# A change to a kernel

A Trainium2 kernel in raw Bass. Each change is traced through the code before it is run; then its result is given, and at the end why.

## The inputs

From the reference program:

~~~python
kernel_name = 'mk_seq_preln_d1_jaxref_r4_335a24'
~~~

The reference program's inputs, by name, type and shape:

~~~text
L0_attn_x: float32 [8, 1024, 256]
L0_attn_ln_g: float32 [256]
L0_attn_ln_b: float32 [256]
L0_attn_W_in: float32 [1024, 256]
L0_attn_conv_w: float32 [512, 4]
L0_attn_conv_b: float32 [512]
L0_attn_W_xp: float32 [48, 512]
L0_attn_W_dt: float32 [512, 16]
L0_attn_b_dt: float32 [512]
L0_attn_A_log: float32 [512, 16]
L0_attn_D: float32 [512]
L0_attn_W_out: float32 [256, 512]
L0_ffn_router_w: float32 [256, 8]
L0_ffn_router_b: float32 [8]
L0_ffn_we_gate: float32 [8, 256, 256]
L0_ffn_we_up: float32 [8, 256, 256]
L0_ffn_we_down: float32 [8, 256, 256]
~~~

## The kernel

This version passes the check below. Parts that the changes do not touch are left out, as marked.

~~~python
from contextlib import ExitStack
import numpy as np
import concourse.bass as bass
from concourse import mybir
F32 = mybir.dt.float32
U32 = mybir.dt.uint32
ALU = mybir.AluOpType
ACT = mybir.ActivationFunctionType
AX_X = mybir.AxisListType.X
P = 128
BATCH, SEQ, DM = 8, 1024, 256
DI, NS, TAPS, RANK = 512, 16, 4, 16
NE = 8
T = 512
NQ = BATCH * SEQ // T
QT = T // P
DC = DM // P
CC = DI // P
R = 4
G = NS // R
J = P // 32
UN = CC * G
EPS = 1e-5
CAP = NQ * T + P
ZERO_PAGE = NE * CAP
ROWS = ZERO_PAGE + P
RW = DM + 2
NOWHERE = 4.0 * NQ * T
LAST = 3 * NE - 2
NTH = 16
FIRST = -UN - 7
SCATTER = 8
LG, PL, WT = 2, 13, 3
NX, NY = 7, 2
LATE_FROM = UN * NQ + 1
TILE_AT = [17, 20, 22, 24, 26, 28, 29, 31]
TAIL_AT = 9
# ... lines 38 to 42 left out
        self.tiles = before.tiles + before.nk if before else 0
# ... lines 44 to 54 left out
ALL = []
for q in range(NQ):
    ALL.append(Batch(q, ALL[-1] if ALL else None))
TILES = 2 * QT * NQ + NE - 1
assert ALL[-1].tiles + ALL[-1].nk == TILES
NT, NK = QT * NQ, LAST
BEGINS = {}
# ... lines 62 to 65 left out
TOTAL_SLOTS = ALL[-1].at[-1] + 9
OWN = ALL[-1].tiles
NEW_ROWS = 15
def scattered(s):
    return [(g.q, k, t) for g in ALL for (k, t), at in g.scatter.items() if at == s]
def tiles_in(s, late=None):
    return [BEGINS[s]] if s in BEGINS and late in (None, s >= LATE_FROM) else []
MAKES = {(-21, 2): ["X0"], (-20, 1): ["X1"], (-20, 3): ["U0"], (-19, 4): ["U1"], (-17, 1): ["W0"], (-17, 2): ["W1"],
# ... lines 74 to 77 left out
TAKES = {(-20, 0): ["X0"], (-20, 2): ["X1"], (-19, 2): ["U0"], (-18, 0): ["U1"], (-17, 1): ["W0"], (-16, 1): ["W1"],
# ... lines 79 to 93 left out
def listed(table, first, s, place):
    return [(q, k) for q in range(NQ) for k in (table if q > 0 else first).get((s - UN * q, place), [])]
def pieces(s, at, first):
    return [(q, c) for q in range(NQ) for c in range(CC) if s == UN * q + (at if q > 0 else first)[c]]
def ahead(s, n, second):
    return [q for q in range(NQ) if s == (second if q == 1 else UN * (q - 2) + n)]
def made_in(s, place):
    return listed(MAKES, MAKES0, s, place)
def taken_in(s, place):
    return listed(TAKES, TAKES0, s, place)
TURNED, DOWN = [], []
# ... lines 105 to 109 left out
RESULTS_BEFORE = [sum(d[0] < s for d in DOWN) for s, _ in TURNED]
TOKENS_BEFORE = [n for _, n in DOWN]
TOKENS_WITH = [sum(t[0] <= s for t in TURNED) for s, _ in DOWN]
LATE = len(TURNED)
RING = [item for s in range(FIRST, TOTAL_SLOTS) for place in range(5) for item in made_in(s, place)]
MADE = {item: k + 1 for k, item in enumerate(RING)}
TAKEN = {item: k + 1 for k, item in enumerate(RING)}
FIVE = sum(q == 0 and name[0] in "XUWPZ" or name == "D0" and q == 0 for q, name in RING)
assert all(q == 0 for q, _ in RING[:FIVE])
BANK = {item: k % 5 if k < FIVE else 0 for k, item in enumerate(RING)}
BEFORE = {}
for k, item in enumerate(RING):
    BEFORE[item] = next((o for o in reversed(RING[max(0, k - 5):k]) if BANK[o] == BANK[item]), None)
MADE_ALL, TAKEN_ALL = {}, {}
# ... lines 124 to 126 left out
def mamba_moe(nc, x, w_in, w_xp, w_dt, w_out, w_moe, chan, a_log, ln_gb, r_w, r_b, consts, out):
    with ExitStack() as ctx:
        def sb(name, shape, dt=F32):
            return ctx.enter_context(nc.sbuf_tensor(name, shape, dt))
        def ps(name, shape):
            return ctx.enter_context(nc.psum_tensor(name, shape, F32))
        def sem(name):
            return ctx.enter_context(nc.semaphore(name))
        arena = sb("arena", [P, 5 * 2048 - 1018 + 14336])
        def lies(at, *shape):
            n, names = int(np.prod(shape)), "abcd"[:len(shape)]
            flat = arena[:, at:at + n]
            if len(shape) == 1:
                return flat
            return flat.rearrange(f"p ({' '.join(names)}) -> p {' '.join(names)}", **dict(zip(names[1:], shape[1:])))
# ... lines 142 to 149 left out
        REPS = 9222
# ... lines 151 to 164 left out
        before = const_s[:, P + 32:2 * P + 32]
# ... lines 166 to 168 left out
        AT = 2 * P + 32 + 2 * NE
# ... lines 170 to 217 left out
        te_pad = sb("te_pad", [P, NE], U32)
        turn = sb("turn", [P, LAST], U32)
        xt = sb("xt", [P, NX, RW])
        xT = sb("xT", [P, 2, DC, P])
        yt = sb("yt", [P, NY, DM])
        FREE = 6 * DM * NE
        xt_own = lies(FREE, NEW_ROWS, RW)
        past2 = lies(FREE + NEW_ROWS * RW, LAST, NE + 2)
        turnf = lies(FREE + NEW_ROWS * RW + LAST * (NE + 2), LAST)
        yt_own = lies(REPS + 4 * J * T, LAST, DM)
        assert FREE + NEW_ROWS * RW + LAST * (NE + 3) <= REPS + 4 * J * T and LAST * DM <= 3 * J * T
        th = sb("th", [P, 2, DC, P])
        hT = sb("hT", [P, 2, DC, P])
# ... lines 231 to 237 left out
        bc_d = nc.dram_tensor("bc_d", (2 * NS, T), F32, kind="Internal").ap()
        dt_d = nc.dram_tensor("dt_d", (2, 2, CC, P, T), F32, kind="Internal").ap()
        sorted_x = nc.dram_tensor("sorted_x", (ROWS, RW), F32, kind="Internal").ap()
# ... lines 241 to 287 left out
        s_gap = sem("s_gap")
        s_ge = sem("s_ge")
        s_w12 = sem("s_w12")
        s_hot = sem("s_hot")
        s_place = sem("s_place")
        s_pos = sem("s_pos")
        s_past = sem("s_past")
        s_te = sem("s_te")
        s_sct = [[sem(f"s_sct{k}{i}") for i in range(2)] for k in range(2)]
        s_swap = sem("s_swap")
        s_xt = [sem(f"s_xt{i}") for i in range(NX)]
        s_wall = sem("s_wall")
        s_turn = sem("s_turn")
        s_th = sem("s_th")
        s_last = sem("s_last")
        s_wgu = [sem(f"s_wgu{i}") for i in range(2)]
        s_wdn = [sem(f"s_wdn{i}") for i in range(2)]
        s_ta = sem("s_ta")
        s_tg = sem("s_tg")
        s_td = sem("s_td")
        s_xv = sem("s_xv")
        s_yv = sem("s_yv")
        s_tanh = sem("s_tanh")
        s_ga = sem("s_ga")
        s_h = sem("s_h")
        s_add = sem("s_add")
        s_order = sem("s_order")
        s_token = sem("s_token")
        s_none = sem("s_none")
        s_state = sem("s_state")
        s_pad = sem("s_pad")
        s_tables = sem("s_tables")
        s_zero = sem("s_zero")
        x_v = x.rearrange("b (h i p) d -> (b h) p i d", h=SEQ // T, p=P)
        out_v = out.rearrange("b (h i p) d -> (b h) p i d", h=SEQ // T, p=P)
        out_rows = out.rearrange("b s d -> (b s) d")
        def wait(eng, s, value):
            if value > 0:
                eng.wait_ge(s, value)
        def rows_of(v):
            k = v - OWN
            return xt[:, v % NX, :] if k < 0 else xt_own[:, k, :] if k < NEW_ROWS else xt[:, k - NEW_ROWS, :]
        def result_of(v):
            return yt[:, v % NY, :] if v < OWN else yt_own[:, v - OWN, :]
        def by_parity(v):
            return 16 * (v // 2 + 1)
        def late_pg(v):
            return p_g[:, :, :].rearrange("p f t -> p (f t)") if v % 2 == 0 else yps[:, :]
        def gate(g, v):
            return late_pg(v)[:, 0:DM].rearrange("p (c t) -> p c t", t=P) if v >= LATE else p_g[:, 0:DC, :]
        def up(g, v):
            return late_pg(v)[:, DM:2 * DM].rearrange("p (c t) -> p c t", t=P) if v >= LATE else p_g[:, DC:2 * DC, :]
        def scattered_all(eng, k, q):
            eng.wait_ge(s_sct[k][q % 2], 16 * QT * (q // 2 + 1))
        def bank(q, name):
            k = BANK[q, name]
            return dA[:, k - 1, :] if k > 0 else ring[:, :]
        block = ctx.enter_context(nc.Block())
        @block.sync
        def _(sp):
# ... lines 348 to 355 left out
            def load_x(q):
                wait(sp, s_x2w, 16 * (q - 2))
                wait(sp, s_xf, q - 2)
                sp.dma_start(xs[:, q % 3], x_v[q]).then_inc(s_x[q % 3], 16)
            def store_bc(q):
                wait(sp, s_ract, TAKEN[q, "P0"])
                for g in range(G):
                    wait(sp, s_b[g], 64 * q)
                    wait(sp, s_c[g], 64 * q)
                sp.dma_start(bc_d, xd[RANK:RANK + 2 * NS, :]).then_inc(s_bcw, 16)
            def load_b(q, g):
                wait(sp, s_bcw, 16 * q + 16)
                wait(sp, s_dbu, UN * q - G + g + 1)
                for r in range(R):
                    src = bc_d[R * g + r:R * g + r + 1, :].to_broadcast([32, T])
                    sp.dma_start(b_bc[32 * r:32 * r + 32, g, :], src).then_inc(s_b[g], 16)
            def load_c(q, g):
                used = UN * q - G + g + 1
                wait(sp, s_bcw, 16 * q + 16)
                wait(sp, s_m2, used)
                wait(sp, s_hp, used)
                if q % 2 == 1:
                    sp.wait_ge(s_last, UN * (q // 2) + UN - G + g + 1)
                for r in range(R):
                    src = bc_d[NS + R * g + r:NS + R * g + r + 1, :].to_broadcast([32, T])
                    sp.dma_start(c_bc[32 * r:32 * r + 32, g, :], src).then_inc(s_c[g], 16)
            def store_dt(q, c):
                wait(sp, s_rdt[c % 2], 64 * (2 * (q - 2) + c // 2 + 1))
                wait(sp, s_rdtu[c % 2], 64 * (2 * (q - 2) + c // 2 + 1))
                sp.wait_ge(s_dt, CC * q + c + 1)
                for k, src in enumerate((dtb, dtub)):
                    sp.dma_start(dt_d[q % 2, k, c], src[:, c % 2, :]).then_inc(s_dtw[c % 2], 16)
            def load_rep(q, c, part):
                used = G * (CC * q + c - 1)
                sp.wait_ge(s_dtw[c % 2], 32 * (2 * q + c // 2 + 1))
                wait(sp, s_exp, J * used)
                wait(sp, s_dbu, used)
                for k, (dst, s) in enumerate(((rep_dt, s_rdt), (rep_dtu, s_rdtu))):
                    src = dt_d[q % 2, k, c].rearrange("(j d) t -> d j t", j=J)
                    for r in part:
                        sp.dma_start(dst[32 * r:32 * r + 32, c % 2], src).then_inc(s[c % 2], 16)
            def store_x2(q):
                wait(sp, s_ract, TAKEN_ALL[q, "O"])
                sp.dma_start(out_v[q], xs[:, q % 3]).then_inc(s_x2w, 16)
            def tile_row(eng, g, k):
                return eng.value_load(tb[0:1, g.b, k:k + 1], min_val=0, max_val=ZERO_PAGE)
            def load_tile(g, k):
                v = g.tiles + k
                if k == 0:
                    scattered_all(sp, 0, g.q)
                    scattered_all(sp, 1, g.q)
                    sp.wait_ge(s_te, g.q + 1)
                    if g.q == NQ - 1:
                        sp.wait_ge(s_zero, 16 * (NE + 1))
                if v < OWN:
                    wait(sp, s_add, 16 * (v - NX + 1))
                elif k == 0:
                    sp.wait_ge(s_dbu, UN * NQ)
                    sp.wait_ge(s_exp, J * UN * NQ)
                elif k == NEW_ROWS:
                    sp.wait_ge(s_add, 16 * OWN)
                if v >= OWN:
                    sp.wait_ge(s_xt[v % NX], 16 * (v // NX))
                at = tile_row(sp, g, k)
                sp.dma_start(rows_of(v), sorted_x[bass.ds(at, P), :]).then_inc(s_xt[v % NX], 16)
            chosen = {}
            def load_expert(g, k):
                v = g.tiles + k
                sp.wait_ge(s_te, g.q + 1)
                e = chosen[v] = sp.value_load(te[0:1, g.b, k:k + 1], min_val=0, max_val=NE - 1)
                wait(sp, s_tg, v - 1)
                sp.dma_start(w_e[:, v % 2, 0:DC * 2 * DM],
                             w_moe[bass.ds(e, 1), :, 0:DC * 2 * DM].rearrange("a p n -> p (a n)")).then_inc(s_wgu[v % 2], 16)
            def load_down(g, k):
                v = g.tiles + k
                e = chosen.pop(v)
                wait(sp, s_td, v - 1)
                sp.dma_start(w_e[:, v % 2, DC * 2 * DM:DC * 3 * DM],
                             w_moe[bass.ds(e, 1), :, DC * 2 * DM:DC * 3 * DM].rearrange("a p n -> p (a n)")).then_inc(s_wdn[v % 2], 16)
            def no_tokens(e):
                sp.wait_ge(s_none, 2)
                if e < NE:
                    sp.wait_ge(s_pad, 1)
                    at = sp.value_load(te_pad[0:1, e:e + 1], min_val=0, max_val=ZERO_PAGE - T - P)
                    dst, n = sorted_x[bass.ds(at, T + P), :].rearrange("(k p) d -> p k d", p=P), (T + P) // P
                else:
                    dst, n = sorted_x[ZERO_PAGE:ROWS, :].rearrange("(k p) d -> p k d", p=P), 1
                sp.dma_start(dst, nothing.unsqueeze(1).to_broadcast([P, n, RW])).then_inc(s_zero, 16)
            def load_late(e):
                if e < 4:
                    sp.wait_ge(s_ring, max(MADE_ALL[NQ - 1, kind] for kind in "ZW"))
                elif e < 6:
                    sp.wait_ge(s_ring, MADE_ALL[NQ - 1, "D"])
                    sp.wait_ge(s_bcw, 16 * NQ)
                    for i in range(2):
                        sp.wait_ge(s_dtw[i], 64 * NQ)
                else:
                    sp.wait_ge(s_exp, J * (UN * NQ - G))
                    sp.wait_ge(s_dbu, UN * NQ - G)
                sp.dma_start(arena[:, 6 * DM * e:6 * DM * (e + 1)], w_moe[e]).then_inc(s_wall, 16)
            sp.wait_ge(s_init, 9)
            sp.wait_ge(s_w2, 96)
            for s in range(FIRST, TOTAL_SLOTS):
# ... lines 459 to 493 left out
                if q == NQ - 1:
                    for e, at in enumerate((11, 11, 12, 12, 13, 13, 14, 14, 15)):
                        if n == at:
                            no_tokens(e)
            sp.wait_ge(s_add, 16 * TILES)
            sp.wait_ge(s_x2w, 16 * NQ)
        @block.tensor
        def _(pe):
            pe.wait_ge(s_w, 80)
            pe.wait_ge(s_init, 9)
            def transpose_x(q, c):
                pe.wait_ge(s_xn, q + 1)
                for i in range(QT):
                    last = pe.transpose(bank(q, f"X{c}")[:, i * P:(i + 1) * P], xn[:, i, c * P:(c + 1) * P], ident)
                last.then_inc(s_ring, 1)
            def in_proj(q, ch):
                name = f"U{ch}" if ch < CC else f"Z{ch - CC}"
                pe.wait_ge(s_ract, TAKEN_ALL[q, "X"])
                for c in range(DC):
                    last = pe.matmul(bank(q, name), w_in_s[:, c, ch * P:(ch + 1) * P], xnT[:, c, :], start=c == 0, stop=c == DC - 1)
                last.then_inc(s_ring, 1)
            def conv(q, c):
                if q == 0:
                    pe.wait_ge(s_diag, (TAPS + 1) * (c + 1))
                pe.wait_ge(s_ract, TAKEN[q, f"U{c}"])
                for k in range(TAPS):
                    last = pe.matmul(bank(q, f"W{c}"), d_conv[:, c, k, :], ubuf[:, c % 2, k:k + T], start=k == 0, stop=k == TAPS - 1)
                last.then_inc(s_ring, 1)
            def x_proj(q):
                if q == 0:
                    pe.wait_ge(s_w2, 96)
                pe.wait_ge(s_uc, q + 1)
                for c in range(CC):
                    last = pe.matmul(bank(q, "P0")[0:RANK + 2 * NS, :], w_xp_s[:, c, :], uc[:, q % 2, c, :], start=c == 0, stop=c == CC - 1)
                last.then_inc(s_ring, 1)
            def dt_proj(q, c):
                pe.wait_ge(s_ract, TAKEN[q, "P0"])
                pe.matmul(bank(q, f"D{c}"), w_dt_s[:, c * P:(c + 1) * P], xd[:], start=True, stop=True).then_inc(s_ring, 1)
            def out_proj(q, a):
                pe.wait_ge(s_yg, CC * (q + 1))
                pe.wait_ge(s_xs, q + 1)
                for i in range(2 * a, 2 * a + 2):
                    for c in range(CC):
                        pe.matmul(ring[:, i % 2 * DM:i % 2 * DM + DM], sz[:, q % 2, c, i * P:(i + 1) * P],
                                  w_out_s[:, c, :], start=c == 0, stop=False)
                    last = pe.matmul(ring[:, i % 2 * DM:i % 2 * DM + DM], ident, xs[:, q % 3, i, :], start=False, stop=True)
                last.then_inc(s_ring, 1)
            def transpose_xf(q, c):
                pe.wait_ge(s_xf, q + 1)
                for i in range(QT):
                    last = pe.transpose(ring[:, i * P:(i + 1) * P], xf[:, q % 2, i, c * P:(c + 1) * P], ident)
                last.then_inc(s_ring, 1)
            def router(q):
                pe.wait_ge(s_ract, TAKEN_ALL[q, "F"])
                pe.matmul(ring[:, 0:QT * NE].rearrange("p (i e) -> p i e", e=NE), const_s[0:1, 2 * P + 32 + NE:2 * P + 33 + NE].to_broadcast([1, P]),
                          rb_s[0:1, :].unsqueeze(1).to_broadcast([1, QT, NE]), start=True, stop=False, skip_group_check=True)
                for i in range(QT):
                    for c in range(DC):
                        last = pe.matmul(ring[:, i * NE:(i + 1) * NE], xfT[:, c, i * P:(i + 1) * P], rw_s[:, c, :],
                                         start=False, stop=c == DC - 1, skip_group_check=True)
                last.then_inc(s_ring, 1)
            def ranks(q):
# ... lines 556 to 559 left out
                rows = ring[:, 0:(n + 2) * NE].rearrange("p (i e) -> p i e", e=NE)
                pe.matmul(rows[:, 0:n + 1], ident, r5[:, n:n + 1, :].to_broadcast([P, n + 1, NE]), start=True, stop=False, skip_group_check=True)
                pe.matmul(rows[:, n + 1:n + 2], ident, r5[:, n + 1:n + 2, :], start=False, stop=False, skip_group_check=True)
                for k in range(2):
                    pe.matmul(rows[:, 0:n], before, hot[:, k, 0:n, :], start=False, stop=False, skip_group_check=True)
                    for i in range(n):
                        later = n + 1 - i
                        last = pe.matmul(rows[:, i + 1:n + 2], ones, hot[:, k, i:i + 1, :].to_broadcast([P, later, NE]),
                                         start=False, stop=k == 1 and i == n - 1, skip_group_check=True)
                last.then_inc(s_ring, 1)
            def make(item):
                last = BEFORE[item]
                if last:
                    pe.wait_ge(s_ract, TAKEN[last])
                q, kind, c = item[0], item[1][0], int(item[1][1])
                if kind == "X":
                    transpose_x(q, c)
                if kind == "U":
                    in_proj(q, c)
                if kind == "Z":
                    in_proj(q, CC + c)
                if kind == "W":
                    conv(q, c)
                if kind == "P":
                    x_proj(q)
                if kind == "D":
                    dt_proj(q, c)
                if kind == "O":
                    out_proj(q, c)
                if kind == "F":
                    transpose_xf(q, c)
                if kind == "R":
                    router(q)
                if kind == "K":
                    ranks(q)
            def weigh(u):
# ... lines 596 to 599 left out
                if g == 0:
                    wait(pe, s_yg, CC * q + c)
                    pe.matmul(yps[:], d_skip[:, c, :], uc[:, q % 2, c, :], start=True, stop=False, skip_group_check=True)
                pe.wait_ge(s_m2, u + 1)
                pe.wait_ge(s_hp, u + 1)
                for j in range(J):
                    last = pe.matmul(yps[32 * j:32 * j + 32, :], sumsel, hs[:, u % 3, j, :],
                                     start=False, stop=g == G - 1, skip_group_check=True)
                last.then_inc(s_ymm, 1)
            def down(g, k):
                v = g.tiles + k
                pe.wait_ge(s_h, v + 1)
                pe.wait_ge(s_wdn[v % 2], by_parity(v))
                wait(pe, s_yv, v)
                wait(pe, s_xv, TOKENS_BEFORE[v])
                for c in range(DC):
                    col = DC * 2 * DM + c * DM
                    last = pe.matmul(p_a[:, DM:2 * DM], hT[:, v % 2, c, :], w_e[:, v % 2, col:col + DM], start=c == 0, stop=c == DC - 1)
                last.then_inc(s_td, 1)
            def tile_transpose(g, k):
                v = g.tiles + k
                pe.wait_ge(s_xt[v % NX], 16 * (v // NX + 1))
                wait(pe, s_xv, v)
                wait(pe, s_yv, RESULTS_BEFORE[v])
                for c in range(DC):
                    last = pe.transpose(p_a[:, c * P:(c + 1) * P], xt[:, v % NX, c * P:(c + 1) * P], ident)
                last.then_inc(s_ta, 1)
            def gate_up(g, k):
                v = g.tiles + k
                pe.wait_ge(s_xv, v + 1)
                pe.wait_ge(s_wgu[v % 2], by_parity(v))
                wait(pe, s_h, v)
                for f in range(4):
                    for c in range(DC):
                        col = c * 2 * DM + f * P
                        last = pe.matmul(p_g[:, f, :], w_e[:, v % 2, col:col + P], xT[:, v % 2, c, :], start=c == 0, stop=c == DC - 1)
                last.then_inc(s_tg, 1)
            def late_transpose(g, k):
                v = g.tiles + k
                pe.wait_ge(s_xt[v % NX], 16 * (v // NX + 1))
                if v == LATE:
                    pe.wait_ge(s_m2, UN * NQ)
                    pe.wait_ge(s_h3, UN * NQ)
                wait(pe, s_xv, v - 1)
                for c in range(DC):
                    last = pe.transpose(dA[:, 2 + v % 2, c * P:(c + 1) * P], rows_of(v)[:, c * P:(c + 1) * P], ident)
                last.then_inc(s_ta, 1)
            expert = {}
            def late_gate_up(g, k):
                v = g.tiles + k
                pe.wait_ge(s_te, g.q + 1)
                e = expert[v] = pe.value_load(te[0:1, g.b, k:k + 1], min_val=0, max_val=NE - 1)
                pe.wait_ge(s_xv, v + 1)
                if v == LATE:
# ... lines 654 to 660 left out
            def late_turn(g, k):
                v = g.tiles + k
                pe.wait_ge(s_h, v + 1)
                wait(pe, s_th, v - LATE - 1)
                for c in range(DC):
                    last = pe.transpose(dA[:, v % 2, c * P:(c + 1) * P], hT[:, v % 2, c, :], ident)
                last.then_inc(s_turn, 1)
            def late_down(g, k):
                v = g.tiles + k
                pe.wait_ge(s_th, v - LATE + 1)
                wait(pe, s_yv, v)
                e = expert.pop(v)
                for c in range(DC):
                    last = pe.matmul(p_a[:, DM:2 * DM], hT2[:, v % 2, c, :], arena[:, bass.ds(e * (6 * DM) + (4 + c) * DM, DM)],
                                     start=c == 0, stop=c == DC - 1)
                last.then_inc(s_td, 1)
            for s in range(FIRST, TOTAL_SLOTS):
                for g, k in tiles_in(s - 3, False):
                    down(g, k)
                for g, k in tiles_in(s - 4, True):
                    late_down(g, k)
                for g, k in tiles_in(s - 3, True):
                    late_turn(g, k)
                for item in made_in(s, 0):
                    make(item)
                if 0 < s <= UN * NQ:
                    weigh(s - 1)
                for g, k in tiles_in(s - 1, False):
                    gate_up(g, k)
                for g, k in tiles_in(s - 1, True):
                    late_gate_up(g, k)
                for item in made_in(s, 1):
                    make(item)
                for g, k in tiles_in(s, False):
                    tile_transpose(g, k)
                for g, k in tiles_in(s, True):
                    late_transpose(g, k)
                for item in made_in(s, 2):
                    make(item)
                for item in made_in(s, 3):
                    make(item)
                for item in made_in(s, 4):
                    make(item)
            pe.wait_ge(s_order, 3)
            pe.wait_ge(s_add, pe.value_load(turn[0:1, 5:6], min_val=16 * OWN, max_val=16 * TILES))
        @block.scalar
        def _(act):
            act.wait_ge(s_w, 80)
            act.wait_ge(s_init, 9)
            def decay_rates():
                act.wait_ge(s_w2, 96)
                act.activation(a_s[:], a_s[:], ACT.Exp).then_inc(s_a, 1)
                act.wait_ge(s_a, 1)
                act.activation(a_s[:], a_s[:], ACT.Copy, scale=-1.0).then_inc(s_a, 1)
                act.wait_ge(s_a, 2)
            def diagonals(c):
                for k in range(TAPS):
                    act.activation(d_conv[:, c, k, :], ident, ACT.Copy, scale=chan_s[:, c, k:k + 1]).then_inc(s_diag, 1)
                act.activation(d_skip[:, c, :], ident, ACT.Copy, scale=chan_s[:, c, TAPS + 2:TAPS + 3]).then_inc(s_diag, 1)
            def totals(q):
                act.wait_ge(s_x[q % 3], 16 * (q // 3 + 1))
                wait(act, s_rs[0], q)
                free(0, q)
                for i in range(QT):
                    last = act.activation(xn[:, i, :], xs[:, q % 3, i, :], ACT.Copy, scale=-1.0 / DM, accum_out=rst[:, 0, i, 11:12])
                last.then_inc(s_tot, 1)
            def free(k, q):
                if k == 0:
                    if q > 0:
                        act.wait_ge(s_ring, MADE_ALL[q - 1, "X"])
                    if q >= 3:
                        act.wait_ge(s_ring, MADE[q - 3, "R0"])
                elif q >= 2:
                    act.wait_ge(s_ring, MADE_ALL[q - 2, "F"])
                    scattered_all(act, 0, q - 2)
                    scattered_all(act, 1, q - 2)
            def squares(k, q):
                if k == 0:
                    act.wait_ge(s_tot, q + 1)
                else:
                    act.wait_ge(s_mean, q + 1)
                    wait(act, s_rs[k], q)
                unread = xn if k == 0 else xf[:, q % 2]
                free(k, q)
                for i in range(QT):
                    last = act.activation(unread[:, i, 0:DM], xs[:, q % 3, i, :], ACT.Square, bias=rst[:, k, i, 11:12], accum_out=square[:, k, i:i + 1])
                last.then_inc(s_sq[k], 1)
            def norm_x(q):
                act.wait_ge(s_rs[0], q + 1)
                for i in range(QT):
                    last = act.activation(xn[:, i, :], xs[:, q % 3, i, :], ACT.Identity, scale=rst[:, 0, i, 5:6], bias=rst[:, 0, i, 7:8])
                last.then_inc(s_xn, 1)
                act.wait_ge(s_xn, q + 1)
                for i in range(QT):
                    last = act.activation(xs[:, q % 3, i, :], xs[:, q % 3, i, :], ACT.Identity, scale=rst[:, 0, i, 8:9], bias=rst[:, 0, i, 6:7])
                last.then_inc(s_xs, 1)
            def norm_x2(q):
                act.wait_ge(s_rs[1], q + 1)
                for i in range(QT):
                    last = act.activation(xf[:, q % 2, i, 0:DM], xs[:, q % 3, i, :], ACT.Identity, scale=rst[:, 1, i, 1:2], bias=rst[:, 1, i, 3:4])
                last.then_inc(s_xf, 1)
                act.wait_ge(s_tables, 5)
                act.activation(xf[:, q % 2, :, DM + 1].bitcast(U32), token[:, QT * q:QT * q + QT], ACT.Copy).then_inc(s_token, 1)
            def take_u(q, c):
                v = CC * q + c
                if v >= 2:
                    act.wait_ge(s_ring, MADE[(v - 2) // CC, f"W{(v - 2) % CC}"])
                head = zero3[:] if q % 2 == 0 else halo[:, c, :]
                act.activation(ubuf[:, c % 2, 0:TAPS - 1], head, ACT.Copy).then_inc(s_halo, 1)
                act.wait_ge(s_halo, v + 1)
                if q % 2 == 0:
                    act.activation(halo[:, c, :], bank(q, f"U{c}")[:, T - TAPS + 1:T], ACT.Copy)
                act.activation(ubuf[:, c % 2, TAPS - 1:], bank(q, f"U{c}"), ACT.Copy).then_inc(s_ract, 1)
            def take_conv(q, c):
                wait(act, s_yg, CC * (q - 2) + c + 1)
                act.activation(uc[:, q % 2, c, :], bank(q, f"W{c}"), ACT.Identity, bias=chan_s[:, c, TAPS:TAPS + 1]).then_inc(s_ract, 1)
            def take_z(q, c):
                if q >= 2:
                    act.wait_ge(s_ring, MADE_ALL[q - 2, "O"])
                act.activation(sz[:, q % 2, c, :], bank(q, f"Z{c}"), ACT.Copy).then_inc(s_ract, 1)
            def take_xd(q):
                wait(act, s_bcw, 16 * q)
                n = RANK + 2 * NS
                act.activation(xd[0:n, :], bank(q, "P0")[0:n, :], ACT.Copy).then_inc(s_ract, 1)
            def take_dt(q, c):
                wait(act, s_dtw[c % 2], 32 * (2 * q + c // 2))
                act.activation(dtub[:, c % 2, :], bank(q, f"D{c}"), ACT.Abs, bias=chan_s[:, c, TAPS + 1:TAPS + 2])
                act.activation(dtb[:, c % 2, :], bank(q, f"D{c}"), ACT.Relu, bias=chan_s[:, c, TAPS + 1:TAPS + 2]).then_inc(s_ract, 1)
            def exp_abs(q, c):
                v = CC * q + c
                act.wait_ge(s_ract, TAKEN[q, f"D{c}"])
                act.activation(dtub[:, c % 2, :], dtub[:, c % 2, :], ACT.Exp, scale=-1.0).then_inc(s_e, 1)
                act.wait_ge(s_e, v + 1)
                wait(act, s_sub, v)
                act.activation(t_s[:], dtub[:, c % 2, :], ACT.Identity, bias=1.0).then_inc(s_one, 1)
                act.wait_ge(s_one, v + 1)
                act.activation(t_s[:], t_s[:], ACT.Identity, bias=1.0, scale=-1.0).then_inc(s_s, 1)
            def log_one(q, c):
                act.wait_ge(s_t, CC * q + c + 1)
                act.activation(dtub[:, c % 2, :], dtub[:, c % 2, :], ACT.Ln, bias=1.0).then_inc(s_l, 1)
            def silu_u(q):
                act.wait_ge(s_ract, TAKEN_ALL[q, "W"])
                act.activation(uc[:, q % 2], uc[:, q % 2], ACT.Silu).then_inc(s_uc, 1)
            def silu_z(q):
                act.wait_ge(s_ract, TAKEN_ALL[q, "Z"])
                act.activation(sz[:, q % 2], sz[:, q % 2], ACT.Silu).then_inc(s_sz, 1)
# ... lines 807 to 849 left out
            def decay(u, j):
                q, n = u // UN, u % UN
                c = n // G
                act.wait_ge(s_rdt[c % 2], 64 * (2 * q + c // 2 + 1))
                if u == 0:
                    act.wait_ge(s_ract, TAKEN[RING[FIVE - 1]])
                wait(act, s_m01 if j < 2 else s_m2 if j == 2 else s_h3, u)
                if u > 0 and (u - 1) // UN % 2 == 0 and j != 3:
                    act.wait_ge(s_carry01 if j < 2 else s_carry2, UN * ((u - 1) // UN // 2) + (u - 1) % UN + 1)
                act.activation(dA[:, j, :], rep_dt[:, c % 2, j, :], ACT.Exp, scale=a_s[:, n, j:j + 1]).then_inc(s_exp, 1)
            def keep01(u):
                act.wait_ge(s_m01, u + 1)
                act.activation(carry[:, u % UN, 0:2], dA[:, 0:2, T - 1], ACT.Copy).then_inc(s_carry01, 1)
            def keep2(u):
                act.wait_ge(s_m2, u + 1)
                act.activation(carry[:, u % UN, 2:3], dA[:, 2, T - 1:T], ACT.Copy).then_inc(s_carry2, 1)
            def keep3(u):
                q, n = u // UN, u % UN
                count = UN * (q // 2) + n + 1
                act.wait_ge(s_h3, u + 1)
                act.activation(carry[:, n, 3:4], hs[:, u % 3, 3, T - 1:T], ACT.Copy).then_inc(s_carry3, 1)
                act.wait_ge(s_carry3, count)
                act.wait_ge(s_c[n % G], 64 * (q + 1))
                act.activation(hs[:, u % 3, 3, T - 1:T], carry[:, n, 3:4], ACT.Copy, scale=c_bc[:, n % G, T - 1:T]).then_inc(s_last, 1)
            def gap_exp(q):
                act.wait_ge(s_gap, q + 1)
                act.activation(gap[:, :, 1], gap[:, :, 0], ACT.Exp).then_inc(s_ge, 1)
            def second_weight(q):
                act.wait_ge(s_w12, WT * (q + 1))
                scattered_all(act, 0, q)
                act.activation(xf[:, q % 2, :, DM], wv[:, 1], ACT.Copy).then_inc(s_swap, 1)
            def take_xt(g, k):
                v = g.tiles + k
                act.wait_ge(s_ta, v + 1)
                wait(act, s_tg, v - 1)
                src = dA[:, 2 + v % 2, 0:DM] if v >= LATE else p_a[:, 0:DM]
                act.activation(xT[:, v % 2], src.rearrange("p (c t) -> p c t", t=P), ACT.Copy).then_inc(s_xv, 1)
            def take_y(g, k):
                v = g.tiles + k
                act.wait_ge(s_td, v + 1)
                if v < LATE:
                    wait(act, s_ta, TOKENS_WITH[v])
                if v < OWN:
                    wait(act, s_add, 16 * (v - NY + 1))
                elif k == 0:
                    act.wait_ge(s_ymm, UN * NQ)
                act.activation(result_of(v), p_a[:, DM:2 * DM], ACT.Copy, scale=rows_of(v)[:, DM:DM + 1]).then_inc(s_yv, 1)
            def late_take(g, k):
                v = g.tiles + k
                act.wait_ge(s_turn, v - LATE + 1)
                wait(act, s_td, v - 1)
                act.activation(hT2[:, v % 2], dA[:, v % 2, 0:DM].rearrange("p (c t) -> p c t", t=P), ACT.Copy).then_inc(s_th, 1)
            def tanh(g, k):
                v = g.tiles + k
                act.wait_ge(s_tg, v + 1)
                wait(act, s_h, v - 1)
                act.activation(th[:, v % 2], gate(g, v), ACT.Tanh, scale=0.5).then_inc(s_tanh, 1)
            diagonals(0)
            for s in range(FIRST, TOTAL_SLOTS):
# ... lines 909 to 947 left out
                for item in taken_in(s, 4):
                    take(item)
                for g, k in tiles_in(s):
                    take_xt(g, k)
                if 0 <= s + 1 < UN * NQ:
                    decay(s + 1, 2)
                if 0 <= s < UN * NQ and q % 2 == 0:
                    keep3(s)
                for g, k in tiles_in(s - 1):
                    tanh(g, k)
                if n == 3 and 0 <= q - 1 < NQ:
                    norm_x2(q - 1)
                if s in (FIRST + 3, FIRST + 4, FIRST + 5):
# ... lines 961 to 964 left out
        def _(dve):
            def tables():
                dve.wait_ge(s_w, 80)
                dve.tensor_reduce(lane[:, 0:1], before, AX_X, ALU.add).then_inc(s_tables, 1)
                dve.tensor_scalar(r5[:, QT, :], iota, float(CAP), None, ALU.mult).then_inc(s_tables, 1)
                dve.tensor_scalar(r5[:, QT + 1, :], iota, 0.0, None, ALU.mult).then_inc(s_tables, 1)
                dve.wait_ge(s_tables, 1)
                dve.tensor_scalar(lane[:, 1:2], lane[:, 0:1], -1.0, float(P - 1), ALU.mult, ALU.add).then_inc(s_tables, 1)
                dve.wait_ge(s_tables, 4)
                dve.tensor_scalar(token[:], rows_k, lane[:, 1:2], None, ALU.add).then_inc(s_tables, 1)
                dve.tensor_scalar(past[:, :, NE + 1], rows_k[:, 0:LAST], 1.0, None, ALU.mult).then_inc(s_tables, 1)
            def scan(u, j):
                q, n = u // UN, u % UN
                first = q % 2 == 0
                init = 0.0 if first else carry[:, n, j:j + 1]
                out_ap = hs[:, u % 3, j, :] if j == 3 else dA[:, j, :]
                dve.wait_ge(s_exp, J * u + (1, 2, 4, 3)[j])
                dve.wait_ge(s_dbu, u + 1)
                if not first:
                    dve.wait_ge((s_carry01, s_carry01, s_carry2, s_carry3)[j], UN * (q // 2) + n + 1)
                return dve.tensor_tensor_scan(out_ap, dA[:, j, :], hs[:, u % 3, j, :], init, ALU.mult, ALU.add)
            def unit_first(u):
                q, n = u // UN, u % UN
                g = n % G
                scan(u, 0)
                scan(u, 1).then_inc(s_scan, 1)
                dve.wait_ge(s_scan, 2 * u + 1)
                dve.wait_ge(s_c[g], 64 * (q + 1))
                dve.tensor_tensor(hs[:, u % 3, 0:2], dA[:, 0:2], c_bc[:, g, :].unsqueeze(1).to_broadcast([P, 2, T]),
                                  ALU.mult).then_inc(s_m01, 1)
            def unit_third(u):
                scan(u, 3).then_inc(s_h3, 1)
            def unit_second(u):
                scan(u, 2).then_inc(s_scan, 1)
            def unit_last(u):
                q, n = u // UN, u % UN
                g = n % G
                dve.wait_ge(s_scan, 2 * u + 2)
                dve.tensor_tensor(hs[:, u % 3, 2], dA[:, 2], c_bc[:, g, :], ALU.mult).then_inc(s_m2, 1)
            def gated(q, c):
                dve.wait_ge(s_ymm, UN * q + G * (c + 1))
                dve.wait_ge(s_sz, q + 1)
                dve.tensor_tensor(sz[:, q % 2, c, :], yps[:], sz[:, q % 2, c, :], ALU.mult).then_inc(s_yg, 1)
            def route(q):
                count = [LG * q]
                def then(ins):
                    ins.then_inc(s_lg, 1)
                    count[0] += 1
                    dve.wait_ge(s_lg, count[0])
# ... lines 1014 to 1024 left out
            def weights(q):
                count = [WT * q]
                def then(ins):
                    ins.then_inc(s_w12, 1)
                    count[0] += 1
                    dve.wait_ge(s_w12, count[0])
                e, w0 = gap[:, :, 1], xf[:, q % 2, :, DM]
                dve.wait_ge(s_ge, q + 1)
                wait(dve, s_swap, q)
                then(dve.tensor_scalar(wv[:, 0], e, 1.0, 2.0, ALU.add, ALU.mult))
                then(dve.reciprocal(w0, wv[:, 0]))
                then(dve.tensor_tensor(wv[:, 1], w0, e, ALU.mult))
            def place(q):
                done = [PL * q]
                def step_of(ins):
                    ins.then_inc(s_place, 1)
                    done[0] += 1
                    return done[0]
# ... lines 1043 to 1046 left out
                dve.wait_ge(s_tables, 6)
                a = step_of(dve.tensor_tensor(row2[:], hot[:], r5[:, 0:QT, :].unsqueeze(1).to_broadcast([P, 2, QT, NE]), ALU.mult))
                b = step_of(dve.tensor_tensor(full[:, :, 1:NTH], r5[:, QT + 1, :].unsqueeze(2).to_broadcast([P, NE, NTH - 1]),
                                              rows_k[:, 0 if last else 1:NTH - 1 if last else NTH].unsqueeze(1).to_broadcast([P, NE, NTH - 1]),
# ... lines 1051 to 1060 left out
                dve.wait_ge(s_place, c)
                e = step_of(dve.tensor_tensor_scan(upto[:], ones_e.to_broadcast([P, NE + 1]), count_e[:], 0.0, ALU.mult, ALU.add))
                dve.wait_ge(s_place, e)
                f = step_of(dve.tensor_tensor(past[:, 0:nk, 0:NE + 1], upto[:].unsqueeze(1).to_broadcast([P, nk, NE + 1]),
                                              iota_k[:, 0:nk].unsqueeze(2).to_broadcast([P, nk, NE + 1]), ALU.is_le))
                g5 = step_of(dve.scalar_tensor_tensor(base[:, 1:NE + 1], upto[:, 0:NE], -float(P), head[:], ALU.mult, ALU.add))
                h = step_of(dve.tensor_scalar(some[:], upto[:], float(nk), None, ALU.min))
                dve.wait_ge(s_place, g5)
                i = step_of(dve.tensor_tensor(step[:, 0:NE + 1], base[:, 1:NE + 2], base[:, 0:NE + 1], ALU.subtract))
                dve.wait_ge(s_place, f)
                dve.tensor_reduce(tef[:, 0:nk], past[:, 0:nk, 1:NE], AX_X, ALU.add).then_inc(s_past, 1)
                dve.wait_ge(s_place, h)
                j = step_of(dve.tensor_tensor(taken[:], some[:, 1:NE + 1], some[:, 0:NE], ALU.subtract))
                dve.wait_ge(s_place, i)
                dve.wait_ge(s_past, q + 1)
                starts = past2 if last else past
                if last:
                    dve.wait_ge(s_dbu, UN * NQ)
                    dve.wait_ge(s_exp, J * UN * NQ)
                k = step_of(dve.tensor_tensor(starts[:, 0:nk], past[:, 0:nk], step[:].unsqueeze(1).to_broadcast([P, nk, NE + 2]), ALU.mult))
                dve.wait_ge(s_place, j)
                dve.scalar_tensor_tensor(r5[:, QT + 1, :], taken[:], -float(P), r5[:, QT + 1, :], ALU.mult, ALU.add).then_inc(s_state, 1)
                dve.tensor_copy(te[:, g.b, 0:nk], tef[:, 0:nk])
                dve.wait_ge(s_place, k)
                m = step_of(dve.tensor_reduce(tbf[:, 0:nk], starts[:, 0:nk], AX_X, ALU.add))
                dve.wait_ge(s_place, m)
                dve.tensor_scalar(tb[:, g.b, 0:nk], tbf[:, 0:nk], float(ZERO_PAGE), None, ALU.min).then_inc(s_te, 1)
                assert done[0] == PL * (q + 1)
                if last:
                    dve.tensor_tensor(past[:, :, 1:NE + 1], past[:, :, 1:NE + 1],
                                      count_e[:, 1:NE + 1].unsqueeze(1).to_broadcast([P, LAST, NE]), ALU.mult).then_inc(s_order, 1)
                    dve.wait_ge(s_order, 1)
                    dve.tensor_reduce(turnf, past[:, :, 1:NE + 1], AX_X, ALU.add).then_inc(s_order, 1)
                    dve.wait_ge(s_order, 2)
                    dve.tensor_scalar(turn[:], turnf, 16.0, 16.0 * OWN, ALU.mult, ALU.add).then_inc(s_order, 1)
            def activate(g, k):
                v = g.tiles + k
                dve.wait_ge(s_tanh, v + 1)
                dve.scalar_tensor_tensor(th[:, v % 2], th[:, v % 2], 1.0, gate(g, v), ALU.add, ALU.mult).then_inc(s_ga, 1)
                dve.wait_ge(s_ga, v + 1)
                if v < LATE + 2:
                    wait(dve, s_td, v - 1)
                else:
                    dve.wait_ge(s_turn, v - LATE - 1)
                dve.tensor_tensor(hT[:, v % 2], th[:, v % 2], up(g, v), ALU.mult).then_inc(s_h, 1)
            for s in range(FIRST, TOTAL_SLOTS):
                q, n = s // UN, s % UN
                unit = 0 <= s < UN * NQ
                tail = 0 <= q - 1 < NQ
                if unit:
                    unit_first(s)
                if unit:
                    unit_third(s)
                for p in range(NQ):
                    if s == UN * (p + 1) + 8:
                        weights(p)
                        place(p)
                if unit:
                    unit_second(s)
                for g, k in tiles_in(s - 2):
                    activate(g, k)
                if unit:
                    unit_last(s)
                if unit and n in (4, 8, 12):
                    gated(q, n // G - 1)
                if tail and n == 0:
                    gated(q - 1, CC - 1)
                if n == 6 and tail:
                    route(q - 1)
                if s == FIRST + 4:
                    tables()
        @block.gpsimd
        def _(pool):
            pool.memset(base[:, 0:1], 0.0).then_inc(s_init, 1)
            pool.memset(base[:, NE + 1:NE + 2], float(ZERO_PAGE)).then_inc(s_init, 1)
            pool.memset(step[:, NE + 1:NE + 2], 1.0).then_inc(s_init, 1)
            pool.memset(count_e[:, 0:1], 0.0).then_inc(s_init, 1)
            pool.memset(xd[:], 0.0).then_inc(s_init, 1)
            pool.memset(nhalf[:], -0.5).then_inc(s_init, 1)
            pool.memset(one[:], 1.0).then_inc(s_init, 1)
            pool.memset(mshare[:], -1.0 / DM).then_inc(s_init, 1)
            pool.memset(zero3[:], 0.0).then_inc(s_init, 1)
            pool.wait_ge(s_init, 9)
            def deviation(q):
                count = [3 * q]
                def then(ins):
                    ins.then_inc(s_pow[0], 1)
                    count[0] += 1
                    pool.wait_ge(s_pow[0], count[0])
                def cols(i):
                    return rst[:, 0, :, i:i + 2]
                pool.wait_ge(s_sq[0], q + 1)
                wait(pool, s_xs, q)
                pool.tensor_scalar(rst[:, 0, :, 0], square[:, 0], 1.0 / DM, EPS, ALU.mult, ALU.add)
                then(pool.tensor_scalar(rst[:, 0, :, 1], square[:, 0], (1.0 + EPS) / DM, EPS * EPS, ALU.mult, ALU.add))
                then(pool.tensor_tensor(cols(4), cols(0), nhalf[:, 0:2].unsqueeze(1).to_broadcast([P, QT, 2]), ALU.pow))
                then(pool.tensor_tensor(cols(6), cols(4), rst[:, 0, :, 11:12].to_broadcast([P, QT, 2]), ALU.mult))
                pool.tensor_tensor(rst[:, 0, :, 8], rst[:, 0, :, 4], one[:], ALU.add).then_inc(s_rs[0], 1)
            def deviation2(q):
                pool.wait_ge(s_sq[1], q + 1)
                wait(pool, s_xf, q)
                pool.tensor_scalar(rst[:, 1, :, 0], square[:, 1], 1.0 / DM, EPS, ALU.mult, ALU.add).then_inc(s_pow[1], 1)
                pool.wait_ge(s_pow[1], 2 * q + 1)
                pool.tensor_tensor(rst[:, 1, :, 1], rst[:, 1, :, 0], nhalf[:], ALU.pow).then_inc(s_pow[1], 1)
                pool.wait_ge(s_pow[1], 2 * q + 2)
                pool.tensor_tensor(rst[:, 1, :, 3], rst[:, 1, :, 11], rst[:, 1, :, 1], ALU.mult).then_inc(s_rs[1], 1)
            def mean(q):
                pool.wait_ge(s_ract, TAKEN_ALL[q, "O"])
                wait(pool, s_xf, q)
                pool.tensor_tensor(rst[:, 1, :, 11], total[:], mshare[:], ALU.mult).then_inc(s_mean, 1)
            def drive(u):
                q, n = u // UN, u % UN
                c, g = n // G, n % G
                pool.wait_ge(s_rdtu[c % 2], 64 * (2 * q + c // 2 + 1))
                pool.wait_ge(s_b[g], 64 * (q + 1))
                wait(pool, s_ymm, u - 2)
                pool.tensor_tensor(hs[:, u % 3], rep_dtu[:, c % 2], b_bc[:, g, :].unsqueeze(1).to_broadcast([P, J, T]), ALU.mult).then_inc(s_dbu, 1)
            def weigh(u):
                q, n = u // UN, u % UN
                g = n % G
                pool.wait_ge(s_h3, u + 1)
                pool.wait_ge(s_c[g], 64 * (q + 1))
                end = T - 1 if q % 2 == 0 else T
                pool.tensor_tensor(hs[:, u % 3, 3, 0:end], hs[:, u % 3, 3, 0:end], c_bc[:, g, 0:end], ALU.mult).then_inc(s_hp, 1)
            def round_off(q, c):
                pool.wait_ge(s_s, CC * q + c + 1)
                pool.tensor_tensor(t_s[:], t_s[:], dtub[:, c % 2, :], ALU.add).then_inc(s_t, 1)
            def less_lost(q, c):
                v = CC * q + c
                pool.wait_ge(s_l, v + 1)
                pool.wait_ge(s_t, v + 1)
                pool.tensor_tensor(dtub[:, c % 2, :], dtub[:, c % 2, :], t_s[:], ALU.add).then_inc(s_sub, 1)
            def plus_relu(q, c):
                v = CC * q + c
                pool.wait_ge(s_sub, v + 1)
                pool.tensor_tensor(dtb[:, c % 2, :], dtb[:, c % 2, :], dtub[:, c % 2, :], ALU.add).then_inc(s_sp, 1)
            def dtu(q, c):
                pool.wait_ge(s_sp, CC * q + c + 1)
                pool.wait_ge(s_uc, q + 1)
                pool.tensor_tensor(dtub[:, c % 2, :], dtb[:, c % 2, :], uc[:, q % 2, c, :], ALU.mult).then_inc(s_dt, 1)
            def scatter(q, k, t):
                pool.wait_ge(s_pos, q + 1)
                pool.wait_ge(s_w12, WT * (q + 1))
                pool.wait_ge(s_token, q + 1)
                if k == 1:
                    pool.wait_ge(s_swap, q + 1)
                if q == NQ - 1:
                    pool.wait_ge(s_zero, 16 * (NE + 1))
                pool.indirect_dma_start(out=sorted_x, out_offset=bass.IndirectOffsetOnAxis(ap=pos[:, q % 2, k, t:t + 1], axis=0),
                                        in_=xf[:, q % 2, t, :], in_offset=None).then_inc(s_sct[k][q % 2], 16)
            def add_rows(g, k):
                v = g.tiles + k
                pool.wait_ge(s_yv, v + 1)
                pool.wait_ge(s_x2w, 16 * (g.q + 1))
                if v <= OWN:
                    wait(pool, s_add, 16 * v)
                else:
                    pool.wait_ge(s_order, 3)
                    pool.wait_ge(s_add, 16 * v)
                number = rows_of(v)[:, DM + 1:DM + 2].bitcast(U32)
                pool.indirect_dma_start(out=out_rows, out_offset=bass.IndirectOffsetOnAxis(ap=number, axis=0), in_=result_of(v), in_offset=None,
                                        bounds_check=NQ * T - 1, oob_is_err=False, compute_op=ALU.add).then_inc(s_add, 16)
            def no_token():
                pool.wait_ge(s_ring, MADE_ALL[NQ - 2, "O"])
                pool.memset(nothing, 0.0).then_inc(s_none, 1)
                pool.wait_ge(s_none, 1)
                pool.memset(nothing[:, DM + 1:DM + 2].bitcast(U32), int(NOWHERE)).then_inc(s_none, 1)
            for s in range(FIRST, TOTAL_SLOTS):
                q, n = s // UN, s % UN
                if 0 <= s + 1 < UN * NQ:
                    drive(s + 1)
                for g, k in tiles_in(s - 4, False):
                    add_rows(g, k)
                for g, k in tiles_in(s - 5, True):
                    add_rows(g, k)
                for p, k, t in scattered(s):
                    scatter(p, k, t)
                for p in ahead(s, 10, -16):
                    deviation(p)
                if 0 <= s < UN * NQ:
                    weigh(s)
                if n == 3 and 0 <= q - 1 < NQ:
                    deviation2(q - 1)
                if s == UN * (NQ - 1) + 8:
                    no_token()
                for p, k in pieces(s, (-8, -3, 0, 2), (-11, -1, 1, 2)):
                    less_lost(p, k)
                if n == 2 and 0 <= q - 1 < NQ:
                    mean(q - 1)
                for p, k in pieces(s, (-7, -2, 0, 4), (-11, -1, 1, 4)):
# ... lines 1251 to 1255 left out
def program(nc, args):
    mamba_moe(nc, *args)
def kernel(**inputs):
# ... lines 1259 to 1261 left out
    def rows(a, k):
        return a.reshape(k, P, -1).transpose(1, 0, 2)
    def cols(a, k):
        return a.reshape(k, P).T
    w_dt = np.zeros((P, DI), np.float32)
    w_dt[:RANK] = i["attn_W_dt"].T
    chan = np.concatenate([rows(i["attn_conv_w"], CC)] + [cols(i[n], CC)[:, :, None] for n in
                          ("attn_conv_b", "attn_b_dt", "attn_D")], axis=2)
    a_log = i["attn_A_log"].reshape(CC, J, 32, G, R).transpose(4, 2, 0, 3, 1).reshape(P, UN, J)
# ... lines 1271 to 1274 left out
    consts = np.concatenate([np.eye(P), lane[:, None] % 32 == np.arange(32)[None, :],
                             lane[:, None] < lane[None, :], np.ones((P, P)), np.tile(np.arange(NE), (P, 1)),
                             np.ones((P, NE)), np.tile(P * np.arange(NT), (P, 1)), np.tile(np.arange(NK), (P, 1))],
# ... lines 1278 to 1294 left out
    args = [nc.dram_tensor(f"in_{k}", a.shape, mybir.dt.from_np(a.dtype), kind="ExternalInput").ap()
            for k, a in arrays.items()]
    args.append(nc.dram_tensor("out_0", (BATCH, SEQ, DM), F32, kind="ExternalOutput").ap())
# ... lines 1298 to 1303 left out
~~~

## The check

Each version is built for the chip and then run in the instruction-level simulator with its race detector on. The run must end, and the outputs must be finite and agree with the reference within bounds. A version can fail by a data race, a semaphore race, a deadlock, NaN or inf, wrong values, a read of memory that it has not written, or a refusal by the build. The simulator fills memory that was never written with NaN and refuses most reads of bytes that still belong to an earlier tile. The race detector takes semaphore waits and drains, with what follows from them, as order. Queue order serves between TensorE's matmuls and transposes, except in the row-tile case below; on another engine it does not order a compute instruction's write after an earlier compute instruction's read, whatever the distance. It also counts as data races, when nothing orders them, two engines on one PSUM bank and 32-partition quadrant, reads included; two matmuls from different row tiles of one tiling mode into one bank and quadrant; and two Pool instructions in which different Q7 cores both read or both write the same 16 partitions, the cores being counted from each operand's start partition. A wait on an engine's compute instruction covers its earlier compute instructions. Most reads of SBUF or PSUM bytes last written under another tensor's name are refused, padding included.

## Change 1, to the kernel above

~~~diff
--- before.py
+++ after.py
@@ -701,8 +701,6 @@
                     make(item)
                 for item in made_in(s, 4):
                     make(item)
-            pe.wait_ge(s_order, 3)
-            pe.wait_ge(s_add, pe.value_load(turn[0:1, 5:6], min_val=16 * OWN, max_val=16 * TILES))
         @block.scalar
         def _(act):
             act.wait_ge(s_w, 80)
@@ -1216,7 +1214,8 @@
                     wait(pool, s_add, 16 * v)
                 else:
                     pool.wait_ge(s_order, 3)
-                    pool.wait_ge(s_add, 16 * v)
+                    pool.wait_ge(s_add, pool.value_load(turn[0:1, k:k + 1], min_val=16 * OWN, max_val=16 * TILES))
+                    pool.tensor_scalar(turnf[:, 0:1], turnf[:, 0:1], 1.0, None, ALU.mult).then_inc(s_none, 1)
                 number = rows_of(v)[:, DM + 1:DM + 2].bitcast(U32)
                 pool.indirect_dma_start(out=out_rows, out_offset=bass.IndirectOffsetOnAxis(ap=number, axis=0), in_=result_of(v), in_offset=None,
                                         bounds_check=NQ * T - 1, oob_is_err=False, compute_op=ALU.add).then_inc(s_add, 16)
~~~

### Trace

1. The hunks.
 - Hunk 1, tensor queue tail: removes the waits `s_order >= 3` and `s_add >= turn[0:1, 5:6]`.
 - Hunk 2, `add_rows`, branch v > OWN: the threshold `16 * v` becomes `turn[0:1, k]` loaded on Pool. An in-place `tensor_scalar` on `turnf[:, 0:1]` is added, incrementing `s_none`.

2. Does hunk 1 drop a needed order? Nothing follows these two waits on the tensor queue. The output is still held by `sp.wait_ge(s_add, 16 * TILES)` on the sync queue. No increment went with the removed lines, so this closes.

3. Who writes `turn`, and is it ready? `place` on the last batch writes it from `turnf` with the third `s_order` increment, and `pool.wait_ge(s_order, 3)` precedes the load. The index k runs 1 to 21 and `turn` has LAST = 3*8-2 = 22 columns. The threshold is 16*OWN + 16*sum(past[k,e]*count_e), meaning 16 times OWN plus the tiles of experts finished before slot k. This lies within the min and max given, so the read is sound on its face.

4. Can the wait be met by wrong increments? Suppose expert tile counts of 3, 2, ....
 - v = OWN waits 16*OWN.
 - k=1 and k=2 load 16*OWN, already waited for by Pool.
 - k=3 loads 16*(OWN+3), the sum of every DMA issued so far, so only full completion meets it.
 - k=4 loads that value again.
 - Spare slots at the end all load the total of real tiles.

 The Trainium skill's DMA page warns that DMAs sharing one semaphore can fill a partial count. Here each newly reached threshold equals all issued increments, and every other threshold was already passed on the same queue. The sync queue's `s_add >= 16 * OWN` is passed only by earlier adds, since add OWN is issued after that value. No semaphore race on `s_add` appears.

5. Do overlapping accumulates share rows? Tiles in flight together belong to one expert, and a token picks distinct experts, so their row numbers differ. Padding rows carry `int(NOWHERE)` = 4*NQ*T, past `bounds_check=NQ * T - 1`, and are dropped. Routing lines are partly left out. What is printed gives disjoint destinations, and `scatter` likewise issues several indirect writes into `sorted_x`, those of one `k`, with no wait between them that covers the earlier one. Results: `yt_own` has one slot per tile of the last batch, with no reuse.

6. Can the extra `s_none` increments satisfy `sp.wait_ge(s_none, 2)` early? Both memsets in `no_token` precede, and the added op follows `s_yv >= v+1`. That depends on tiles loaded only after `s_zero` reaches 16*(NE+1), which comes from the DMAs behind those waits. All nine waits are past, so the count above 2 harms nothing.

7. Is the added operand legal, and are its bytes written? `turnf` is SBUF fp32, allowed on Pool, and `tensor_reduce(turnf, ...)` wrote it under the arena's name. Vector reads it for `turn` before the third `s_order` increment, which Pool waits for. So Vector and Pool are ordered on it.

8. Are successive added ops ordered among themselves? Each one reads and writes the same column `turnf[:, 0:1]`. Take k=1 and k=2 in one expert. Pool's sequence is: wait `s_add >= 16*OWN`, op, DMA, then `s_yv >= OWN+3`, `s_x2w`, `s_order >= 3`, `s_add >= 16*OWN`, op.
 - `s_yv` comes from `take_y`, whose chain (`s_td`, `s_ymm`) contains no wait on Pool's op.
 - `s_add` at 16*OWN was met before the first op.
 - `s_none` is incremented by each op and waited for by nobody here.

 So the second op's write follows the first op's read and write by queue order alone. The check says queue order on Pool does not order a write after an earlier read. The Trainium skill's GPSIMD page also says completion does not hold back the next Pool instruction.

9. Could the DMA wait cover it? Only where k starts a new expert must `s_add` include the DMA issued behind the earlier op. With 21 slots and at most eight experts plus the spare group, at least a dozen neighbouring pairs share a threshold. Thus uncovered pairs exist whatever the routing. Each op keeps the same cores on the same partitions, so the different-core clause is not what bites. The unordered read and write is.

10. Weighing: thresholds, destinations and `s_none` hold. The in-place column is rewritten by consecutive Pool instructions with no wait between them for tiles of one expert. The values would stay right, but the detector is expected to report a data race on `turnf` first.

Verdict before the run: it fails with a data race (chance of passing: 22 in 100).

### Result

The version failed with a data race.

~~~text
RaceCondition: Single-core race (core 0)
READ(arena) without proper synchronization with prior op WRITE(arena) which is Pool instruction #1171, but this READ is only synchronized with Pool instructions through #1153.
Prior Instruction I-34658 :  PL TensorScalarPtr wait:S[s_add]>=R[Pool_tmp_load_turn_34648] out=[dt.float32@arena_set+16378:[[23558, 128], [1, 1]]] in=[dt.float32@arena_set+16378:[[23558, 128], [1, 1]], 1] op0=AluOpType.mult reverse0=False op1=AluOpType.bypass reverse1=False apply_transpose=False is_tensor_scalar_addr=False is_scalar_tensor_tensor=False is_tensor_tensor_scan=False negate_second_output=False  update:S[s_none]++1
Current Instruction I-34675 :  PL TensorScalarPtr wait:S[s_add]>=R[Pool_tmp_load_turn_34665] out=[dt.float32@arena_set+16378:[[23558, 128], [1, 1]]] in=[dt.float32@arena_set+16378:[[23558, 128], [1, 1]], 1] op0=AluOpType.mult reverse0=False op1=AluOpType.bypass reverse1=False apply_transpose=False is_tensor_scalar_addr=False is_scalar_tensor_tensor=False is_tensor_tensor_scan=False negate_second_output=False  update:S[s_none]++1
~~~

## Trying a fix

Step 8 found it: I-34658 and I-34675 are two of the added `tensor_scalar` ops, both on offset 16378, the first column of `turnf`. The READ is synchronized only through #1153, short of the earlier op's WRITE at #1171; it needs a wait on that op's `s_none`.

~~~diff
--- before.py
+++ after.py
@@ -1216,4 +1216,5 @@
                     pool.wait_ge(s_order, 3)
                     pool.wait_ge(s_add, pool.value_load(turn[0:1, k:k + 1], min_val=16 * OWN, max_val=16 * TILES))
+                    pool.wait_ge(s_none, k + 1)
                     pool.tensor_scalar(turnf[:, 0:1], turnf[:, 0:1], 1.0, None, ALU.mult).then_inc(s_none, 1)
                 number = rows_of(v)[:, DM + 1:DM + 2].bitcast(U32)
~~~

The memsets bring `s_none` to 2 and each op adds 1, so slot k finds k + 1 once its predecessor completes: no deadlock, and read and write are both ordered. The sync queue's wait for 2 stays safe, because later increments follow the counted ones. The loaded thresholds remain. The main risk is a hidden fault between the accumulating DMAs of one expert, whose destination rows should be disjoint. Chance of passing: 80 in 100.

The patched version passed the check.

The run confirms that a wait on the previous op's completion removes the race, and that no other fault the check looks for was hidden behind it; the patched version was not run on a chip. It cures the fault: `s_none >= k + 1` counts the two memsets and the k - 1 earlier ops. Consecutive added ops can no longer overlap; the loaded `turn` thresholds stay. The printed lines show no second place to mend.

## Why change 1 failed

The rule that decides the case comes from the message: a Pool read of bytes that an earlier Pool instruction wrote needs synchronization with that write, and the check takes semaphore waits and drains, with what follows from them, as such. Before the change no op rewrote `turnf` on Pool, and each add waited for `16 * v`, so no such pair existed.

On a chip this pair does no harm: the multiplier is 1.0 and `turn` is already made. The GPSIMD page's stale-read hazard is between different cores, while these ops give each core the same partitions. There the page is narrower than the message.

The trace in hindsight. The forecast before the first run was right. Step 8 decided it, by noting that `s_none` is waited for by nobody and that a repeated threshold adds no order; step 9 ruled out cover by the DMA.

Step 9 has a false phrase, "Only where k starts a new expert": the first spare slot also raises the threshold. Its count already includes that. For k = 1 to 21 there are 20 neighbouring pairs and at most 8 rises, so at least 12 pairs share a threshold.

Step 10's "with no wait between them" is false as worded: step 8 lists four waits between the two ops, and none of them covers the first op. Step 8 stresses the second op's write; the message names its READ after the first op's WRITE. The range of k in step 3 rests on a left-out `nk`, though `LAST` = 22 agrees. The patch's count k + 1 also rests on left-out lines: they must begin the last batch's tiles in order of k and leave `s_none` alone. The failing run did not settle steps 4 to 6; the patched version keeps the thresholds, the destinations and the `s_none` increments, and its pass bears those conclusions out under the check.

To carry over. When an added instruction on Pool, or on any engine other than TensorE, updates one location in place at each trip, look for a semaphore wait or a drain that covers the previous trip's write. A threshold that repeats from trip to trip gives none.
